# A change to a kernel

A Trainium2 kernel in raw Bass. Each change is traced through the code before it is run; then its result is given, and at the end why.

## The kernel

This version passes the check below.

~~~python
from contextlib import ExitStack
import numpy as np
import concourse.bass as bass
from concourse import mybir
F32 = mybir.dt.float32
F32R = mybir.dt.float32r
I32 = mybir.dt.int32
ALU = mybir.AluOpType
ACT = mybir.ActivationFunctionType
P = 128
QUAD = 32
QUADS = P // QUAD
LOOKED_UP_TABLES = [4, 6, 3, 7, 8, 5, 11, 12, 9, 15, 20, 21]
PLACES = [f for f in range(27) if f not in LOOKED_UP_TABLES] + LOOKED_UP_TABLES
LOOKED_UP = [*range(27 - len(LOOKED_UP_TABLES), 27)]
ROWS_K = 125
def runs(features):
    out = []
    for n, f in enumerate(features):
        if out and out[-1][1] + out[-1][2] == f:
            out[-1][2] += 1
        else:
            out.append([n, f, 1])
    return out
SLOTS = 7
MOVED_SLOTS = 3
K_SLOTS = SLOTS - MOVED_SLOTS
SHORT = QUADS * MOVED_SLOTS - 2
GAP = QUAD - SHORT
def laid_w1(W1, pair_rows):
    n_out, CTX_ROWS = W1.shape[1], (W1.shape[0] - len(pair_rows)) // 2
    laid = np.zeros((P, K_SLOTS, n_out), W1.dtype)
    row = 0
    for j in range(1, len(PLACES)):
        a, q = divmod(j + 1, QUADS)
        at = QUAD * q + (GAP if a < MOVED_SLOTS else 0)
        laid[at:at + j, a if a < MOVED_SLOTS else a - MOVED_SLOTS] = W1[pair_rows[row:row + j]]
        row += j
    for q in range(2):
        laid[QUAD * q + GAP:QUAD * q + GAP + CTX_ROWS, 0] = W1[row:row + CTX_ROWS]
        row += CTX_ROWS
    return laid.reshape(P, -1)
def build_tower(nc, ids, ids_looked_up, dense_ctx_t, tables, W1, b1, W2, b2, W3, out):
    batch, FEATS = ids.shape
    D = tables[0].shape[1]
    TILES = batch // P
    CTX = dense_ctx_t.shape[0]
    H1, H2 = W2.shape
    H1C, H2C = H1 // P, H2 // P
    assert SLOTS == (FEATS - 1 + 1) // QUADS + 1
    UNMOVED = K_SLOTS - 1
    assert QUADS * 2 * MOVED_SLOTS - 2 <= GAP
    FIRST_SLOT = [1, 1, 0, 0]
    CTX_ROWS = CTX // 2
    assert CTX_ROWS <= SHORT
    gathered_features = [f for f in range(FEATS) if f not in LOOKED_UP]
    FGROUPS = [gathered_features[n:n + 4] for n in range(0, len(gathered_features), 4)]
    NFG = len(FGROUPS)
    def group(t, g):
        return FGROUPS[g]
    def rows_gathered(t, g):
        return 16 * sum(len(group(i, g)) for i in range(t + 1))
    NK = len(LOOKED_UP)
    assert NFG == 4
    CHS = [tables[f].shape[0] // ROWS_K for f in LOOKED_UP]
    SIZES = sorted(set(CHS))
    SPRAY = 120
    EMB_RING = 3
    RING = 3
    EARLY = 2
    WARM = 4
    FILL = 2
    DVE_CHS = [ch - 1 for ch in CHS]
    SG = QUADS
    HALF = 2
    UNITS = 2
    GROUPS = P // SG // UNITS
    COLS = FEATS - 1
    WIDTH = HALF * COLS
    ROWS = QUAD * (HALF - 1) + COLS
    PITCH = HALF * QUAD
    assert WIDTH <= PITCH and GROUPS * PITCH * 4 <= 2 * 2048
    with ExitStack() as ctx:
        def sb(name, shape, dt=F32):
            return ctx.enter_context(nc.sbuf_tensor(name, shape, dt))
        def pb(name, shape):
            return ctx.enter_context(nc.psum_tensor(name, shape, F32))
        def sem(name):
            return ctx.enter_context(nc.semaphore(name))
        ids_sb = sb("ids_sb", [P, TILES, FEATS], I32)
        emb = sb("emb", [P, EMB_RING, sum(map(len, FGROUPS)), D])
        embT = sb("embT", [P, TILES, P, QUAD])
        table = sb("table", [P, RING, SIZES[-1], D])
        id_rows_r = sb("id_rows_r", [P, batch], F32R)
        pick = sb("pick", [P, NK], F32R)
        idrel = sb("idrel", [P, 2, batch])
        hi = sb("hi", [P, 2, SIZES[-1], D], F32R)
        lo = sb("lo", [P, 2, SIZES[-1], D], F32R)
        onehot = sb("onehot", [P, 2, SIZES[-1] * batch], F32R)
        base_i = sb("base_i", [P, 2], I32)
        base_f = sb("base_f", [P, 2])
        pairs = sb("pairs", [P, 2, SLOTS, P])
        w1_sb = sb("w1_sb", [P, K_SLOTS, H1])
        w2_sb = sb("w2_sb", [P, H1C, H2])
        w3_sb = sb("w3_sb", [P, H2C])
        b1_sb = sb("b1_sb", [P, H1C])
        b2_sb = sb("b2_sb", [P, H2C])
        h1T = sb("h1T", [P, 2, H1C, P])
        h2T = sb("h2T", [P, 2, H2C, P])
        y_sb = sb("y_sb", [P, TILES])
        ident = sb("ident", [P, P])
        blank = sb("blank", [P, P])
        warm = sb("warm", [P, 1])
        chunk = sb("chunk", [P, 2])
        near = sb("near", [P, batch])
        id_rows = sb("id_rows", [P, batch], I32)
        tr_ps = pb("tr_ps", [P, 2, 4, P])
        gram_ps = pb("gram_ps", [P, UNITS, GROUPS * PITCH])
        acc = pb("acc", [P, 2, 4 * P])
        ids_loaded = sem("ids_loaded")
        first_part_loaded = sem("first_part_loaded")
        table_loaded = [sem(f"table_loaded{r}") for r in range(RING)]
        gathered = [sem(f"gathered{g}") for g in range(NFG)]
        pads_zeroed = sem("pads_zeroed")
        blank_ready = sem("blank_ready")
        ident_zero = sem("ident_zero")
        ident_ready = sem("ident_ready")
        base_i_ready = sem("base_i_ready")
        base_f_ready = sem("base_f_ready")
        first_idrel_ready = sem("first_idrel_ready")
        idrel_ready = sem("idrel_ready")
        near_ready = sem("near_ready")
        chunk_ready = sem("chunk_ready")
        weights_loaded = sem("weights_loaded")
        w1_loaded = sem("w1_loaded")
        onehot_by_dve = sem("onehot_by_dve")
        onehot_by_act = sem("onehot_by_act")
        id_rows_loaded = sem("id_rows_loaded")
        id_rows_zeroed = sem("id_rows_zeroed")
        id_rows_ready = sem("id_rows_ready")
        pick_ready = sem("pick_ready")
        ids_spread = sem("ids_spread")
        hi_ready = sem("hi_ready")
        lo_ready = sem("lo_ready")
        looked_up = sem("looked_up")
        vectors_out = sem("vectors_out")
        transposed = sem("transposed")
        embT_by = [sem("embT_by_dve"), sem("embT_by_act")]
        gram_done = sem("gram_done")
        pairs_by_dve = sem("pairs_by_dve")
        pairs_by_act = sem("pairs_by_act")
        rows_moved = [sem("rows_moved0"), sem("rows_moved1")]
        pairs_zeroed = sem("pairs_zeroed")
        ctx_loaded = sem("ctx_loaded")
        h1_done = sem("h1_done")
        relu1_by_act = sem("relu1_by_act")
        relu1_by_dve = sem("relu1_by_dve")
        h2_done = sem("h2_done")
        relu2_by_act = sem("relu2_by_act")
        relu2_by_dve = sem("relu2_by_dve")
        y_done = sem("y_done")
        y_copied = sem("y_copied")
        stored = sem("stored")
        ORDER = [(t, g) for t in range(TILES) for g in range(NFG)]
        AT_LOOKUP = {2: ORDER[0], 4: ORDER[1], 5: ORDER[2], 7: ORDER[3], 8: ORDER[4], 9: ORDER[5], 10: ORDER[6]}
        def tr(t, groups):
            return [("transposes", t, g) for g in groups if (t, g) in ORDER[len(AT_LOOKUP):]]
        STEPS = tr(1, [3]) + [("gram", 0, 0), ("gram", 0, 1), ("gram", 1, 0)] + tr(2, [0]) + [("gram", 1, 1)] + tr(2, [1])
        STEPS += [("h1", 0, None)] + tr(2, [2, 3]) + [("h2", 0, None), ("gram", 2, 0), ("y", 0, None), ("gram", 2, 1)]
        STEPS += tr(3, [0]) + [("h1", 1, None)] + tr(3, [1, 2]) + [("h2", 1, None)] + tr(3, [3]) + [("y", 1, None)]
        t = TILES - 1
        STEPS += [("gram", t, 0), ("gram", t, 1), ("h1", t - 1, None), ("h1 unmoved slot", t, None), ("h2", t - 1, None),
                  ("h1", t, None), ("y", t - 1, None), ("h2", t, None), ("y", t, None)]
        MOVES = QUADS
        def parts(k):
            return [slice(0, CHS[k] // 2), slice(CHS[k] // 2, CHS[k])] if k < EARLY else [slice(0, CHS[k])]
        def parts_to(k):
            return k + min(k, EARLY)
        def one_hot(k, c):
            return onehot[0:ROWS_K, k % 2, batch * c:batch * (c + 1)]
        def spread_ps(k):
            return gram_ps[:, k % 2, 0:batch]
        def own(k):
            n = SIZES.index(CHS[k])
            return slice(n, n + 1)
        def tr_index(t, g):
            return t * NFG + g
        LAST = TILES - 1
        Y_AT = 3 * P
        def h1_ps(t, n):
            return acc[:, n // 2, P * (n % 2):P * (n % 2 + 1)] if t < LAST else gram_ps[:, n // 2, batch * (n % 2):batch * (n % 2) + P]
        def h2_ps(t, m):
            return tr_ps[:, m, 0, :] if t == LAST - 1 else acc[:, m, 2 * P:3 * P]
        def y_ps(t):
            return acc[:, 0, Y_AT + t:Y_AT + t + 1] if t < LAST - 1 else gram_ps[:, 0, t:t + 1]
        def h1_read(t, n):
            return H1C * t + (n + 1 if t == LAST else 2 * (n // 2 + 1))
        block = ctx.enter_context(nc.Block())
        @block.sync
        def _(sp):
            def load_table(k):
                f, r = LOOKED_UP[k], k % RING
                if k == EARLY:
                    sp.wait_ge(table_loaded[0], 16 * 2)
                if k >= RING:
                    sp.wait_ge(lo_ready, parts_to(k - RING + 1))
                src = tables[f].rearrange("(p c) d -> p c d", c=CHS[k])
                for n, c in enumerate(parts(k) if k == 0 else [slice(0, CHS[k])]):
                    landed = first_part_loaded if k == 0 and n == 0 else table_loaded[r]
                    sp.dma_start(table[0:SPRAY, r, c, :], src[0:SPRAY, c, :]).then_inc(landed, 16)
                    sp.dma_start(table[SPRAY:ROWS_K, r, c, :], src[SPRAY:, c, :]).then_inc(landed, 16)
            sp.dma_start(ids_sb[:, :, :], ids.rearrange("(p t) f -> p t f", t=TILES)).then_inc(ids_loaded, 16)
            for k in range(RING):
                load_table(k)
            def load_context(t):
                for q in range(2):
                    sp.dma_start(pairs[QUAD * q:QUAD * q + CTX_ROWS, t % 2, 0, :],
                                 dense_ctx_t[CTX_ROWS * q:CTX_ROWS * (q + 1), t, :]).then_inc(ctx_loaded, 16)
            sp.dma_start(b1_sb[:, :], b1).then_inc(weights_loaded, 16)
            sp.dma_start(b2_sb[:, :], b2).then_inc(weights_loaded, 16)
            sp.dma_start(w3_sb[:, :], W3).then_inc(weights_loaded, 16)
            for k in range(RING, NK):
                load_table(k)
            sp.dma_start(w1_sb[:, :, :], W1.rearrange("p (a n) -> p a n", a=K_SLOTS)).then_inc(w1_loaded, 16)
            sp.dma_start(w2_sb[:, :, :], W2.rearrange("(c k) n -> k c n", k=P)).then_inc(weights_loaded, 16)
            sp.wait_ge(pairs_zeroed, 1)
            load_context(0)
            load_context(1)
            for t in range(TILES):
                sp.wait_ge(ctx_loaded, 16 * 2 * min(t + 2, TILES))
                for q in range(QUADS):
                    sp.wait_ge(pairs_by_dve, QUADS * (UNITS * (t + 1) - 1) + q + 1)
                    sp.wait_ge(pairs_by_act, QUADS * (UNITS * (t + 1) - 1) + q + 1)
                    sp.dma_start(pairs[QUAD * q + GAP:QUAD * (q + 1), t % 2, MOVED_SLOTS:2 * MOVED_SLOTS, :],
                                 pairs[QUAD * q:QUAD * q + SHORT, t % 2, 0:MOVED_SLOTS, :]).then_inc(rows_moved[t % 2], 16)
                if t + 2 < TILES:
                    sp.wait_ge(rows_moved[t % 2], 16 * MOVES * (t // 2 + 1))
                    load_context(t + 2)
            sp.wait_ge(y_copied, 2)
            sp.dma_start(out.rearrange("(p t) o -> p (t o)", t=TILES), y_sb[:, :]).then_inc(stored, 16)
            sp.wait_ge(stored, 16)
        @block.gpsimd
        def _(pool):
            for n, ch in enumerate(SIZES):
                nc.gpsimd.iota(base_i[:, n:n + 1], pattern=[[0, 1]], base=0,
                               channel_multiplier=-ch).then_inc(base_i_ready, 1)
            nc.gpsimd.memset(ident[:, :], 0.0).then_inc(ident_zero, 1)
            pool.wait_ge(ident_zero, 1)
            nc.gpsimd.affine_select(out=ident[:, :], in_=ident[:, :], compare_op=ALU.not_equal, fill=1.0,
                                    base=0, pattern=[[-1, P]], channel_multiplier=1).then_inc(ident_ready, 1)
            pool.wait_ge(ids_loaded, 16)
            for t in range(TILES):
                for g in range(NFG):
                    if t > 0:
                        pool.wait_ge(gathered[g], rows_gathered(t - 1, g))
                    if t >= EMB_RING:
                        pool.wait_ge(transposed, tr_index(t - EMB_RING, g) + 1)
                    for f in group(t, g):
                        pool.indirect_dma_start(emb[:, t % EMB_RING, gathered_features.index(f), :], None, tables[f],
                                                bass.IndirectOffsetOnAxis(ids_sb[:, t, f:f + 1], 0),
                                                ).then_inc(gathered[g], 16)
        @block.tensor
        def _(pe):
            def transposes(t, g):
                n = tr_index(t, g)
                pe.wait_ge(gathered[g], rows_gathered(t, g))
                if n >= 2:
                    pe.wait_ge(embT_by[n % 2], n // 2)
                first = sum(map(len, FGROUPS[:g]))
                for k in range(len(group(t, g))):
                    last = nc.tensor.transpose(tr_ps[:, n % 2, k, :], emb[:, t % EMB_RING, first + k, :], ident[:, :])
                last.then_inc(transposed, 1)
            def spread_ids(k):
                if k == 2:
                    pe.wait_ge(first_idrel_ready, 1)
                if k >= 3:
                    pe.wait_ge(idrel_ready, k - 2)
                nc.tensor.matmul(spread_ps(k), pick[:, k:k + 1].broadcast_to([P, P]), id_rows_r[:, :],
                                 start=True, stop=True).then_inc(ids_spread, 1)
            def look_up(k):
                b = k % 2
                if k >= 2:
                    pe.wait_ge(vectors_out, k - 1)
                def high(c):
                    for n, part in enumerate(parts(k)):
                        if c == part.start:
                            pe.wait_ge(hi_ready, parts_to(k) + n + 1)
                    if c < DVE_CHS[k]:
                        pe.wait_ge(onehot_by_dve, sum(DVE_CHS[:k]) + c + 1)
                    else:
                        pe.wait_ge(onehot_by_act, k + 1)
                    return nc.tensor.matmul(acc[:, b, 0:batch], hi[0:ROWS_K, b, c, :], one_hot(k, c),
                                            start=(c == 0), stop=False)
                def low(c):
                    for n, part in enumerate(parts(k)):
                        if c == part.start:
                            pe.wait_ge(lo_ready, parts_to(k) + n + 1)
                    return nc.tensor.matmul(acc[:, b, 0:batch], lo[0:ROWS_K, b, c, :], one_hot(k, c),
                                            start=False, stop=(c == CHS[k] - 1))
                for part in (parts(k) if k == 0 else [slice(0, CHS[k])]):
                    for c in range(part.start, part.stop):
                        high(c)
                    for c in range(part.start, part.stop):
                        last = low(c)
                last.then_inc(looked_up, 1)
            def gram(t, n):
                if n == 0:
                    if t == 0:
                        pe.wait_ge(vectors_out, NK)
                    if t == 1:
                        pe.wait_ge(vectors_out, NK + 1)
                    pe.wait_ge(pads_zeroed, t + 1)
                    count = tr_index(t + 1, 0)
                    pe.wait_ge(embT_by[0], -(-count // 2))
                    pe.wait_ge(embT_by[1], count // 2)
                if t > 0:
                    pe.wait_ge(pairs_by_dve, QUADS * (UNITS * (t - 1) + n + 1))
                    pe.wait_ge(pairs_by_act, QUADS * (UNITS * (t - 1) + n + 1))
                vectors = embT[:, t, :, :].rearrange("d p f -> d (p f)")
                for g in range(GROUPS):
                    for s in range(0, SG, HALF):
                        p0 = SG * (GROUPS * n + g) + s
                        last = nc.tensor.matmul(gram_ps[QUAD * s:QUAD * s + ROWS, n, PITCH * g:PITCH * g + WIDTH],
                                                vectors[:, QUAD * p0:QUAD * p0 + ROWS], embT[:, t, p0:p0 + HALF, 1:FEATS],
                                                start=True, stop=True)
                last.then_inc(gram_done, 1)
            def h1(t, slots):
                pe.wait_ge(pairs_by_dve, QUADS * UNITS * (t + 1))
                pe.wait_ge(pairs_by_act, QUADS * UNITS * (t + 1))
                pe.wait_ge(w1_loaded, 16)
                for n in range(H1C):
                    for a in slots:
                        if n == 0 and a == 0:
                            pe.wait_ge(rows_moved[t % 2], 16 * MOVES * (t // 2 + 1))
                        last = nc.tensor.matmul(h1_ps(t, n),
                                                w1_sb[:, a, P * n:P * (n + 1)], pairs[:, t % 2, a + MOVED_SLOTS, :],
                                                start=(a == UNMOVED), stop=(a == UNMOVED - 1))
                    if a == UNMOVED - 1:
                        last.then_inc(h1_done, 1)
            def h2(t):
                pe.wait_ge(weights_loaded, 16 * 4)
                if t == LAST:
                    pe.wait_ge(relu1_by_act, 2 * t)
                    pe.wait_ge(relu1_by_dve, 2 * t)
                if t < LAST - 1:
                    pe.wait_ge(relu1_by_act, 2 * t + 2)
                for m in range(H2C):
                    for c in range(H1C):
                        if m == 0:
                            pe.wait_ge(relu1_by_act if c < 2 else relu1_by_dve, 2 * t + c % 2 + 1)
                        last = nc.tensor.matmul(h2_ps(t, m), w2_sb[:, c, P * m:P * (m + 1)], h1T[:, t % 2, c, :],
                                                start=(c == 0), stop=(c == H1C - 1))
                    last.then_inc(h2_done, 1)
            def y(t):
                if t == LAST - 1:
                    pe.wait_ge(relu1_by_act, 2 * TILES)
                for m in range(H2C):
                    pe.wait_ge((relu2_by_act, relu2_by_dve)[m], t + 1)
                    last = nc.tensor.matmul(y_ps(t), h2T[:, t % 2, m, :], w3_sb[:, m:m + 1],
                                            start=(m == 0), stop=(m == H2C - 1))
                last.then_inc(y_done, 1)
            pe.wait_ge(blank_ready, 1)
            for _ in range(WARM):
                nc.tensor.matmul(tr_ps[:, 1, 0, :], blank[:, :], blank[:, :], start=True, stop=True)
            nc.tensor.matmul(tr_ps[:, 1, 0, 0:P // 2], blank[:, :], blank[:, 0:P // 2], start=True, stop=True)
            pe.wait_ge(ident_ready, 1)
            pe.wait_ge(pick_ready, 1)
            pe.wait_ge(id_rows_ready, 1)
            spread_ids(0)
            spread_ids(1)
            for _ in range(FILL):
                nc.tensor.matmul(tr_ps[:, 1, 0, :], blank[:, :], blank[:, :], start=True, stop=True)
            nc.tensor.matmul(tr_ps[:, 1, 0, 0:P // 2], blank[:, :], blank[:, 0:P // 2], start=True, stop=True)
            for k in range(NK):
                if k in AT_LOOKUP:
                    transposes(*AT_LOOKUP[k])
                look_up(k)
                if k + 2 < NK:
                    spread_ids(k + 2)
            for kind, t, arg in STEPS:
                if kind == "transposes":
                    transposes(t, arg)
                elif kind == "gram":
                    gram(t, arg)
                elif kind == "h1 unmoved slot":
                    h1(t, [UNMOVED])
                elif kind == "h1":
                    h1(t, range(UNMOVED) if t == LAST else [UNMOVED, *range(UNMOVED)])
                elif kind == "h2":
                    h2(t)
                elif kind == "y":
                    y(t)
        def move_pairs(copy, t, n, q, quarters):
            a = FIRST_SLOT[q]
            for s in quarters:
                col = COLS * (s % HALF) + QUADS * a + q - 2
                c0 = (P // SG) * s + GROUPS * n
                src = gram_ps[QUAD * s:QUAD * s + FEATS - 1, n, :].rearrange("r (g c) -> r c g", c=PITCH)
                last = copy(pairs[QUAD * q:QUAD * q + FEATS - 1, t % 2, a:SLOTS, c0:c0 + GROUPS],
                            src[:, col:col + QUADS * (SLOTS - 1 - a) + 1:QUADS, :])
            return last
        def move_vectors(copy, t, g):
            for k, f, n in runs(group(t, g)):
                last = copy(embT[:, t, :, f:f + n],
                            tr_ps[:, tr_index(t, g) % 2, k:k + n, :].rearrange("d f p -> d p f"))
            return last
        @block.vector
        def _(dve):
            def transposes(t, g):
                if tr_index(t, g) % 2 == 0:
                    dve.wait_ge(transposed, tr_index(t, g) + 1)
                    move_vectors(nc.vector.tensor_copy, t, g).then_inc(embT_by[0], 1)
            nc.vector.memset(blank[:, :], 0.0).then_inc(blank_ready, 1)
            for n, ch in enumerate(SIZES):
                nc.vector.memset(chunk[:, n:n + 1], -float(ch - 1)).then_inc(chunk_ready, 1)
            nc.vector.memset(id_rows_r[:, :].bitcast(F32), 0.0).then_inc(id_rows_zeroed, 1)
            dve.wait_ge(base_i_ready, 2)
            nc.vector.tensor_copy(base_f[:, :], base_i[:, :]).then_inc(base_f_ready, 1)
            dve.wait_ge(ident_ready, 1)
            nc.vector.tensor_copy(pick[:, :], ident[:, 0:NK]).then_inc(pick_ready, 1)
            nc.vector.memset(embT[:, 0, :, FEATS:QUAD], 0.0).then_inc(pads_zeroed, 1)
            dve.wait_ge(id_rows_loaded, 16)
            dve.wait_ge(id_rows_zeroed, 1)
            nc.vector.tensor_copy(id_rows_r[0:NK, :], id_rows[0:NK]).then_inc(id_rows_ready, 1)
            dve.wait_ge(base_f_ready, 1)
            dve.wait_ge(ids_spread, 1)
            nc.vector.tensor_scalar(idrel[0:ROWS_K, 0, 0:batch], spread_ps(0)[0:ROWS_K, :], base_f[0:ROWS_K, own(0)], None,
                                    ALU.add).then_inc(first_idrel_ready, 1)
            for k in range(NK):
                r, b = k % RING, k % 2
                if k == 0:
                    dve.wait_ge(first_idrel_ready, 1)
                else:
                    dve.wait_ge(idrel_ready, k)
                if k >= 2:
                    dve.wait_ge(looked_up, k - 1)
                made = 0
                for n, c in enumerate(parts(k)):
                    upto = min(c.stop, DVE_CHS[k]) if k == 0 else DVE_CHS[k]
                    for one in range(made, upto):
                        nc.vector.tensor_scalar(one_hot(k, one), idrel[0:ROWS_K, b, 0:batch], float(one), None,
                                                ALU.is_equal).then_inc(onehot_by_dve, 1)
                    made = upto
                    dve.wait_ge(hi_ready, parts_to(k) + n + 1)
                    for c0 in range(c.start, c.stop, 2):
                        two = slice(c0, c0 + 2)
                        last = nc.vector.tensor_tensor(lo[0:ROWS_K, b, two, :], table[0:ROWS_K, r, two, :],
                                                       hi[0:ROWS_K, b, two, :], ALU.subtract)
                    last.then_inc(lo_ready, 1)
                if k - 1 in AT_LOOKUP:
                    transposes(*AT_LOOKUP[k - 1])
            if NK - 1 in AT_LOOKUP:
                transposes(*AT_LOOKUP[NK - 1])
            nc.vector.memset(pairs[:, :, 0, :], 0.0)
            nc.vector.memset(pairs[:, :, SLOTS - 1, :], 0.0).then_inc(pairs_zeroed, 1)
            for t in range(1, TILES):
                nc.vector.memset(embT[:, t, :, FEATS:QUAD], 0.0).then_inc(pads_zeroed, 1)
            for kind, t, arg in STEPS:
                if kind == "transposes":
                    transposes(t, arg)
                elif kind == "gram":
                    if t >= 2 and arg == 0:
                        dve.wait_ge(h1_done, H1C * (t - 1))
                    if t == 0 and arg == 0:
                        dve.wait_ge(pairs_zeroed, 1)
                    dve.wait_ge(gram_done, UNITS * t + arg + 1)
                    for q in range(QUADS):
                        move_pairs(nc.vector.tensor_copy, t, arg, q, (0, 1)).then_inc(pairs_by_dve, 1)
                elif kind == "h1":
                    dve.wait_ge(weights_loaded, 16 * 4)
                    for n in (2, 3):
                        dve.wait_ge(h1_done, h1_read(t, n))
                        nc.vector.tensor_scalar(h1T[:, t % 2, n, :], h1_ps(t, n), b1_sb[:, n:n + 1], 0.0,
                                                ALU.add, ALU.max).then_inc(relu1_by_dve, 1)
                elif kind == "h2":
                    dve.wait_ge(h2_done, 2 * t + 2)
                    nc.vector.tensor_scalar(h2T[:, t % 2, 1, :], h2_ps(t, 1), b2_sb[:, 1:2], 0.0,
                                            ALU.add, ALU.max).then_inc(relu2_by_dve, 1)
            dve.wait_ge(y_done, TILES)
            nc.vector.tensor_copy(y_sb[:, LAST - 1:TILES], gram_ps[:, 0, LAST - 1:TILES]).then_inc(y_copied, 1)
        @block.scalar
        def _(act):
            def transposes(t, g):
                if tr_index(t, g) % 2 == 1:
                    act.wait_ge(transposed, tr_index(t, g) + 1)
                    move_vectors(nc.scalar.copy, t, g).then_inc(embT_by[1], 1)
            def vectors(k):
                act.wait_ge(looked_up, k + 1)
                src = acc[:, k % 2, 0:batch].rearrange("d (t p) -> d t p", p=P)
                for tiles in ([slice(0, TILES)] if k < NK - 1 else [slice(0, 1), slice(1, TILES)]):
                    nc.scalar.copy(embT[:, tiles, :, LOOKED_UP[k]], src[:, tiles, :]).then_inc(vectors_out, 1)
            act.dma_start(id_rows[0:NK], ids_looked_up).then_inc(id_rows_loaded, 16)
            act.wait_ge(chunk_ready, 2)
            nc.scalar.activation(warm[:, :], chunk[:, 0:1], ACT.Square)
            act.wait_ge(base_f_ready, 1)
            for k in range(NK):
                r, b = k % RING, k % 2
                if k >= 2:
                    act.wait_ge(looked_up, k - 1)
                if k >= 1:
                    act.wait_ge(ids_spread, k + 1)
                    nc.scalar.activation(idrel[0:ROWS_K, b, 0:batch], spread_ps(k)[0:ROWS_K, :],
                                         ACT.Identity, bias=base_f[0:ROWS_K, own(k)]).then_inc(idrel_ready, 1)
                for n, c in enumerate(parts(k)):
                    if k == 0 and n == 0:
                        act.wait_ge(first_part_loaded, 16 * 2)
                    else:
                        act.wait_ge(table_loaded[r], 16 * 2 * (k // RING + 1))
                    nc.scalar.copy(hi[0:ROWS_K, b, c, :], table[0:ROWS_K, r, c, :]).then_inc(hi_ready, 1)
                    if n == 0:
                        if k == 0:
                            act.wait_ge(first_idrel_ready, 1)
                        else:
                            act.wait_ge(idrel_ready, k)
                        nc.scalar.activation(near[0:ROWS_K, 0:batch], idrel[0:ROWS_K, b, 0:batch], ACT.Square,
                                             bias=chunk[0:ROWS_K, own(k)]).then_inc(near_ready, 1)
                    if n == (0 if k == 0 else len(parts(k)) - 1):
                        act.wait_ge(near_ready, k + 1)
                        nc.scalar.activation(one_hot(k, CHS[k] - 1), near[0:ROWS_K, 0:batch], ACT.Relu,
                                             bias=1.0, scale=-1.0).then_inc(onehot_by_act, 1)
                if k >= 1:
                    vectors(k - 1)
                if k - 1 in AT_LOOKUP:
                    transposes(*AT_LOOKUP[k - 1])
            if NK - 1 in AT_LOOKUP:
                transposes(*AT_LOOKUP[NK - 1])
            vectors(NK - 1)
            for kind, t, arg in STEPS:
                if kind == "transposes":
                    transposes(t, arg)
                elif kind == "gram":
                    if t >= 2 and arg == 0:
                        act.wait_ge(h1_done, H1C * (t - 1))
                    if t == 0 and arg == 0:
                        act.wait_ge(pairs_zeroed, 1)
                    act.wait_ge(gram_done, UNITS * t + arg + 1)
                    for q in range(QUADS):
                        move_pairs(nc.scalar.copy, t, arg, q, (2, 3)).then_inc(pairs_by_act, 1)
                elif kind == "h1":
                    act.wait_ge(weights_loaded, 16 * 4)
                    for n in (0, 1):
                        act.wait_ge(h1_done, h1_read(t, n))
                        nc.scalar.activation(h1T[:, t % 2, n, :], h1_ps(t, n), ACT.Relu,
                                             bias=b1_sb[:, n:n + 1]).then_inc(relu1_by_act, 1)
                elif kind == "h2":
                    act.wait_ge(h2_done, 2 * t + 1)
                    nc.scalar.activation(h2T[:, t % 2, 0, :], h2_ps(t, 0), ACT.Relu,
                                         bias=b2_sb[:, 0:1]).then_inc(relu2_by_act, 1)
            act.wait_ge(y_done, LAST - 1)
            nc.scalar.copy(y_sb[:, 0:LAST - 1], acc[:, 0, Y_AT:Y_AT + LAST - 1]).then_inc(y_copied, 1)
def kernel(**inputs):
    import numpy as np
    import concourse.bacc as bacc
    from concourse.bass_utils import run_bass_kernel_spmd
    ids, ctx = inputs["ids"][:, PLACES], inputs["dense_ctx"]
    tiles = ids.shape[0] // P
    by_group = ids.reshape(QUADS, P // QUADS, tiles, -1).transpose(1, 0, 2, 3).reshape(P, tiles, -1)
    places = [(PLACES[i], PLACES[j]) for j in range(len(PLACES)) for i in range(j)]
    pair_rows = [max(ij) * (max(ij) - 1) // 2 + min(ij) for ij in places]
    laid = {
        "ids": by_group.reshape(ids.shape),
        "ids_looked_up": by_group[:, :, LOOKED_UP].transpose(2, 1, 0).reshape(-1, ids.shape[0]),
        "ctx_t": ctx.reshape(P, tiles, -1).transpose(2, 1, 0),
        "W1": laid_w1(inputs["W_top1"], pair_rows),
        "b1": inputs["b_top1"].reshape(-1, P).T,
        "W2": inputs["W_top2"],
        "b2": inputs["b_top2"].reshape(-1, P).T,
        "W3": inputs["W_top3"].reshape(-1, P).T,
    }
    feats = ids.shape[1]
    for f in range(feats):
        laid[f"tbl_{f}"] = inputs[f"tbl_{PLACES[f]}"]
    nc = bacc.Bacc("TRN2", target_bir_lowering=False, num_devices=1)
    arrays, aps = {}, {}
    for name, a in laid.items():
        a = np.ascontiguousarray(a)
        arrays[f"in_{name}"] = a
        aps[name] = nc.dram_tensor(f"in_{name}", a.shape, mybir.dt.from_np(a.dtype), kind="ExternalInput").ap()
    out = nc.dram_tensor("out_y", (ids.shape[0], 1), F32, kind="ExternalOutput").ap()
    build_tower(nc, aps["ids"], aps["ids_looked_up"], aps["ctx_t"], [aps[f"tbl_{f}"] for f in range(feats)],
                aps["W1"], aps["b1"], aps["W2"], aps["b2"], aps["W3"], out)
    r = run_bass_kernel_spmd(nc, [arrays], core_ids=[0])
    return r.results[0]["out_y"]
~~~

## The check

Each version is built for the chip and then run in the instruction-level simulator with its race detector on. The run must end, and the outputs must be finite and agree with the reference within bounds. A version can fail by a data race, a semaphore race, a deadlock, NaN or inf, wrong values, a read of memory that it has not written, or a refusal by the build. The simulator fills memory that was never written with NaN and refuses most reads of bytes that still belong to an earlier tile.

## Change 1, to the kernel above

~~~diff
--- before.py
+++ after.py
@@ -106,8 +106,8 @@
         b1_sb = sb("b1_sb", [P, H1C])
         b2_sb = sb("b2_sb", [P, H2C])
         h1T = sb("h1T", [P, 2, H1C, P])
-        h2T = sb("h2T", [P, 2, H2C, P])
-        y_sb = sb("y_sb", [P, TILES])
+        h2T = sb("h2T", [P, TILES, H2C, P])
+        y_sb = sb("y_sb", [1, batch])
         ident = sb("ident", [P, P])
         blank = sb("blank", [P, P])
         warm = sb("warm", [P, 1])
@@ -159,15 +159,16 @@
         relu2_by_act = sem("relu2_by_act")
         relu2_by_dve = sem("relu2_by_dve")
         y_done = sem("y_done")
-        y_copied = sem("y_copied")
+        y_copied_by_act = sem("y_copied_by_act")
+        y_copied_by_dve = sem("y_copied_by_dve")
         stored = sem("stored")
         ORDER = [(t, g) for t in range(TILES) for g in range(NFG)]
         AT_LOOKUP = {2: ORDER[0], 4: ORDER[1], 5: ORDER[2], 7: ORDER[3], 8: ORDER[4], 9: ORDER[5], 10: ORDER[6]}
         def tr(t, groups):
             return [("transposes", t, g) for g in groups if (t, g) in ORDER[len(AT_LOOKUP):]]
-        STEPS = tr(1, [3]) + [("gram", 0, 0), ("gram", 0, 1), ("gram", 1, 0)] + tr(2, [0]) + [("gram", 1, 1)] + tr(2, [1])
-        STEPS += [("h1", 0, None)] + tr(2, [2, 3]) + [("h2", 0, None), ("gram", 2, 0), ("y", 0, None), ("gram", 2, 1)]
-        STEPS += tr(3, [0]) + [("h1", 1, None)] + tr(3, [1, 2]) + [("h2", 1, None)] + tr(3, [3]) + [("y", 1, None)]
+        STEPS = tr(1, [3]) + [("gram", 0, 0), ("gram", 0, 1)] + tr(2, [0]) + [("gram", 1, 0)] + tr(2, [1]) + [("gram", 1, 1)]
+        STEPS += tr(2, [2]) + [("h1", 0, None)] + tr(2, [3]) + [("h2", 0, None), ("gram", 2, 0)] + tr(3, [0]) + [("gram", 2, 1)]
+        STEPS += [("h1", 1, None)] + tr(3, [1, 2]) + [("h2", 1, None)] + tr(3, [3])
         t = TILES - 1
         STEPS += [("gram", t, 0), ("gram", t, 1), ("h1", t - 1, None), ("h1 unmoved slot", t, None), ("h2", t - 1, None),
                   ("h1", t, None), ("y", t - 1, None), ("h2", t, None), ("y", t, None)]
@@ -186,13 +187,12 @@
         def tr_index(t, g):
             return t * NFG + g
         LAST = TILES - 1
-        Y_AT = 3 * P
         def h1_ps(t, n):
             return acc[:, n // 2, P * (n % 2):P * (n % 2 + 1)] if t < LAST else gram_ps[:, n // 2, batch * (n % 2):batch * (n % 2) + P]
         def h2_ps(t, m):
             return tr_ps[:, m, 0, :] if t == LAST - 1 else acc[:, m, 2 * P:3 * P]
         def y_ps(t):
-            return acc[:, 0, Y_AT + t:Y_AT + t + 1] if t < LAST - 1 else gram_ps[:, 0, t:t + 1]
+            return tr_ps[QUAD * t:QUAD * t + 1, 0 if t < LAST else 1, 1, :]
         def h1_read(t, n):
             return H1C * t + (n + 1 if t == LAST else 2 * (n // 2 + 1))
         block = ctx.enter_context(nc.Block())
@@ -236,9 +236,12 @@
                 if t + 2 < TILES:
                     sp.wait_ge(rows_moved[t % 2], 16 * MOVES * (t // 2 + 1))
                     load_context(t + 2)
-            sp.wait_ge(y_copied, 2)
-            sp.dma_start(out.rearrange("(p t) o -> p (t o)", t=TILES), y_sb[:, :]).then_inc(stored, 16)
-            sp.wait_ge(stored, 16)
+            y_out = out.rearrange("n o -> o n")
+            sp.wait_ge(y_copied_by_act, 1)
+            sp.dma_start(y_out[:, 0:P * LAST], y_sb[:, 0:P * LAST]).then_inc(stored, 16)
+            sp.wait_ge(y_copied_by_dve, 1)
+            sp.dma_start(y_out[:, P * LAST:], y_sb[:, P * LAST:]).then_inc(stored, 16)
+            sp.wait_ge(stored, 16 * 2)
         @block.gpsimd
         def _(pool):
             for n, ch in enumerate(SIZES):
@@ -255,7 +258,12 @@
                         pool.wait_ge(gathered[g], rows_gathered(t - 1, g))
                     if t >= EMB_RING:
                         pool.wait_ge(transposed, tr_index(t - EMB_RING, g) + 1)
+                    if t == LAST:
+                        pool.wait_ge(*[(looked_up, NK), (gram_done, UNITS), (gram_done, 2 * UNITS), (h1_done, H1C)][g])
                     for f in group(t, g):
+                        n = t * len(gathered_features) + gathered_features.index(f)
+                        if n >= 8 and n % 2 == 0 and t < LAST:
+                            pool.wait_ge(onehot_by_dve, min(23 * n // 10 - 13, sum(DVE_CHS)))
                         pool.indirect_dma_start(emb[:, t % EMB_RING, gathered_features.index(f), :], None, tables[f],
                                                 bass.IndirectOffsetOnAxis(ids_sb[:, t, f:f + 1], 0),
                                                 ).then_inc(gathered[g], 16)
@@ -345,19 +353,20 @@
                 if t < LAST - 1:
                     pe.wait_ge(relu1_by_act, 2 * t + 2)
                 for m in range(H2C):
+                    if t > 0:
+                        pe.wait_ge((relu2_by_act, relu2_by_dve)[m], t)
                     for c in range(H1C):
                         if m == 0:
                             pe.wait_ge(relu1_by_act if c < 2 else relu1_by_dve, 2 * t + c % 2 + 1)
                         last = nc.tensor.matmul(h2_ps(t, m), w2_sb[:, c, P * m:P * (m + 1)], h1T[:, t % 2, c, :],
                                                 start=(c == 0), stop=(c == H1C - 1))
                     last.then_inc(h2_done, 1)
-            def y(t):
-                if t == LAST - 1:
-                    pe.wait_ge(relu1_by_act, 2 * TILES)
+            def y(tiles):
                 for m in range(H2C):
-                    pe.wait_ge((relu2_by_act, relu2_by_dve)[m], t + 1)
-                    last = nc.tensor.matmul(y_ps(t), h2T[:, t % 2, m, :], w3_sb[:, m:m + 1],
-                                            start=(m == 0), stop=(m == H2C - 1))
+                    pe.wait_ge((relu2_by_act, relu2_by_dve)[m], tiles[-1] + 1)
+                    for t in tiles:
+                        last = nc.tensor.matmul(y_ps(t), w3_sb[:, m:m + 1], h2T[:, t, m, :],
+                                                start=(m == 0), stop=(m == H2C - 1))
                 last.then_inc(y_done, 1)
             pe.wait_ge(blank_ready, 1)
             for _ in range(WARM):
@@ -389,7 +398,7 @@
                 elif kind == "h2":
                     h2(t)
                 elif kind == "y":
-                    y(t)
+                    y([t] if t == LAST else range(LAST))
         def move_pairs(copy, t, n, q, quarters):
             a = FIRST_SLOT[q]
             for s in quarters:
@@ -474,10 +483,10 @@
                                                 ALU.add, ALU.max).then_inc(relu1_by_dve, 1)
                 elif kind == "h2":
                     dve.wait_ge(h2_done, 2 * t + 2)
-                    nc.vector.tensor_scalar(h2T[:, t % 2, 1, :], h2_ps(t, 1), b2_sb[:, 1:2], 0.0,
+                    nc.vector.tensor_scalar(h2T[:, t, 1, :], h2_ps(t, 1), b2_sb[:, 1:2], 0.0,
                                             ALU.add, ALU.max).then_inc(relu2_by_dve, 1)
-            dve.wait_ge(y_done, TILES)
-            nc.vector.tensor_copy(y_sb[:, LAST - 1:TILES], gram_ps[:, 0, LAST - 1:TILES]).then_inc(y_copied, 1)
+            dve.wait_ge(y_done, 2)
+            nc.vector.tensor_copy(y_sb[:, P * LAST:], y_ps(LAST)).then_inc(y_copied_by_dve, 1)
         @block.scalar
         def _(act):
             def transposes(t, g):
@@ -544,23 +553,26 @@
                                              bias=b1_sb[:, n:n + 1]).then_inc(relu1_by_act, 1)
                 elif kind == "h2":
                     act.wait_ge(h2_done, 2 * t + 1)
-                    nc.scalar.activation(h2T[:, t % 2, 0, :], h2_ps(t, 0), ACT.Relu,
+                    nc.scalar.activation(h2T[:, t, 0, :], h2_ps(t, 0), ACT.Relu,
                                          bias=b2_sb[:, 0:1]).then_inc(relu2_by_act, 1)
-            act.wait_ge(y_done, LAST - 1)
-            nc.scalar.copy(y_sb[:, 0:LAST - 1], acc[:, 0, Y_AT:Y_AT + LAST - 1]).then_inc(y_copied, 1)
+                elif kind == "y" and t < LAST:
+                    act.wait_ge(y_done, 1)
+                    for i in range(LAST):
+                        last = nc.scalar.copy(y_sb[:, P * i:P * (i + 1)], y_ps(i))
+                    last.then_inc(y_copied_by_act, 1)
 def kernel(**inputs):
     import numpy as np
     import concourse.bacc as bacc
     from concourse.bass_utils import run_bass_kernel_spmd
     ids, ctx = inputs["ids"][:, PLACES], inputs["dense_ctx"]
     tiles = ids.shape[0] // P
-    by_group = ids.reshape(QUADS, P // QUADS, tiles, -1).transpose(1, 0, 2, 3).reshape(P, tiles, -1)
+    by_group = ids.reshape(tiles, QUADS, P // QUADS, -1).transpose(2, 1, 0, 3).reshape(P, tiles, -1)
     places = [(PLACES[i], PLACES[j]) for j in range(len(PLACES)) for i in range(j)]
     pair_rows = [max(ij) * (max(ij) - 1) // 2 + min(ij) for ij in places]
     laid = {
         "ids": by_group.reshape(ids.shape),
         "ids_looked_up": by_group[:, :, LOOKED_UP].transpose(2, 1, 0).reshape(-1, ids.shape[0]),
-        "ctx_t": ctx.reshape(P, tiles, -1).transpose(2, 1, 0),
+        "ctx_t": ctx.reshape(tiles, P, -1).transpose(2, 0, 1),
         "W1": laid_w1(inputs["W_top1"], pair_rows),
         "b1": inputs["b_top1"].reshape(-1, P).T,
         "W2": inputs["W_top2"],
~~~

### Trace

1. Hunks in order.
   - `h2T` is indexed by tile, and `y_sb` becomes `[1, batch]`.
   - `y_copied` splits into `y_copied_by_act` and `y_copied_by_dve`.
   - `STEPS` is reordered: grams and transposes interleave, and `("y",0)` and `("y",1)` vanish.
   - `Y_AT` goes, and `y_ps(t)` becomes one row of `tr_ps` at partition 32t.
   - SP stores in two DMAs.
   - Pool gets pacing waits on `looked_up`, `gram_done`, `h1_done` and `onehot_by_dve`.
   - `h2` waits on `relu2_*` for t > 0. `y(tiles)` swaps its operands.
   - The final copies change on DVE and ACT.
   - The host layouts of ids and context change.

2. Layout. Does output order still match? Row p = 4r+q of tile t now holds sample 128t+32q+r. Gram takes `p0 = SG*(GROUPS*n+g)+s`, so q = s and r = 16n+g, and it lands in column `32*s + 16n + g`. That is 32q+r. Context is `ctx.reshape(tiles, P, -1).transpose(2, 0, 1)`, so column 32q+r of tile t is the same sample. The store writes `y_sb[:, P*t + c]` to row 128t+c. Both sides agree. `ids_looked_up` comes from the same array.

3. The y matmul. `w3_sb[:, m:m+1]` is stationary (K=128, M=1) and `h2T[:, t, m, :]` is moving (N=128), so the output is [1,128]. Outputs start at partitions 0, 32, 64 (bank 0) and 96 (bank 1). The Trainium skill's TensorE page allows output starts at 0/32/64/96. For m=0 three groups open in one bank before m=1 continues them. Would a later `start=True` clear an earlier group's bits? The PSUM page gives the zero region as bank × quadrants written. Each group has its own quadrant, so the sums survive.

4. Overlap with h2(2), which uses `tr_ps[:, m, 0, :]`. y(0..2) writes bank 0 at column block 1. Its m=0 part waits `relu2_by_act >= 3`, so ACT has finished bank 0. Its m=1 part waits `relu2_by_dve >= 3`, so DVE has finished bank 1 before y([3]) writes there. ACT reads bank 0 after `y_done >= 1` while PE runs h2(3) in `acc`; y([3]) writes bank 1. DVE reads bank 1 after `y_done >= 2`. Transposes are out of `tr_ps` by then: gram(3,0) waited 8 on each `embT_by`. This closes.

5. Tail order. PE runs h1(3), y(0..2), h2(3), y([3]). ACT runs relu1(3), waits `y_done` 1, makes three copies, then relu2(3). y(0..2) needs only relu2 of tile 2, so there is no cycle. ACT is a FIFO and the increment rides on the last copy. SP waits 1 on each copied semaphore, and finally `stored` 32, the full total of both DMAs. The two halves of `y_sb` are disjoint and both written.

6. `STEPS` by hand: tr13, g00, g01, tr20, g10, tr21, g11, tr22, h1 0, tr23, h2 0, g20, tr30, g21, h1 1, tr31, tr32, h2 1, tr33, g30, g31, h1 2, unmoved 3, h2 2, h1 3, y, h2 3, y. All of `ORDER[7:]` appears once and in order. g10 waits `pairs_by_*` 4; g20 waits 12, from g10; g21 waits 16, from g11; g30 waits 20. DVE for g20 waits `h1_done` 4, from h1 0, earlier on PE; for g30 it waits 8, from h1 1, also earlier. tr20 (n=8) waits `embT_by[0] >= 4`; tr23 (n=11) waits `embT_by[1] >= 5`. PE, DVE and ACT walk the same list. No cycle.

7. Pool waits. For t=3 the groups wait `looked_up` 12, `gram_done` 2, `gram_done` 4, `h1_done` 4. tr30 sits after all lookups, tr31 and tr32 after g11, and tr33 after h1 0. Those producers need only tiles 0 to 2. None of these waits needs a later gather.

8. One-hot pacing. Group sizes are 4, 4, 4, 3. The largest thresholds before a transpose are 10 for (0,2) at lookup 5, 19 for (0,3) at 7, 28 for (1,0) at 8, 37 for (1,1) at 9, 46 for (1,2) at 10. When PE stands before look_up(K), `looked_up` is K, so DVE can finish the one-hots of table K+1 before it blocks. At K=9 that covers eleven tables, and 37 needs about 3.4 chunks each. The table sizes are not printed. For later n the `min` caps at the full count, reached without tile 2. With sizes near 1000 rows (8 chunks, 7 by DVE) 77 are available. This is unlikely to block.

9. Removed y(0) and y(1). They waited `relu2_*`, which also cleared `acc` before the next h1. h2(0) is read at `acc[:, m, 256:384]`; the next write of those bytes is h2(1), whose new `pe.wait_ge((relu2_by_act, relu2_by_dve)[m], t)` waits 1. h2(3) waits 3. The bytes close.

10. The bank question. h1(1) writes `acc[:, 0, 0:256]` and bank 1 likewise, the same banks that relu2(0) reads. Between h2(0) and h1(1) PE waits on `embT_by` 6, `pairs_by_*` 16 and `rows_moved[1]` 64, and all of those increments precede relu2(0) on ACT and DVE. So no semaphore orders these disjoint columns. For h1(2), ACT is ordered through tr33 (`embT_by[1] >= 8`), but DVE's relu2(1) is not. The skill's PSUM page makes a collision an access at the same time. Between h2(0) and h1(1) stand two grams of 32 fp32 matmuls and a transpose group; DVE and ACT read one 128-column tile right after h2. An actual overlap would need a stall of both grams' length. It remains a risk if the detector demands order by bank rather than by bytes.

11. h1T parity: relu1(2) overwrites slot 0 after `h1_done` of tile 2, and PE issued h2(0) long before, completing in order. h1(3) in `gram_ps` uses four separate banks and waits `pairs_by_*` 32. Removing y from `gram_ps` only removes a conflict.

12. Space: `h2T` grows by 2 KiB and `y_sb` by about 2 KiB. With an 8-chunk largest table the sum is near 187 KiB of about 208, so it fits.

13. Operands: ACT and DVE read fp32 PSUM at partitions 0, 32, 64 and 96 and write partition 0 of SBUF. Start partitions are multiples of 32 and the count is one. The DMA is contiguous on both sides.

14. Weighing. Values, bytes and progress close. The riskiest new access is h1(1) into the `acc` banks that relu2(0) reads. Its bytes are disjoint, the later rewrite is closed by the new `relu2` wait in `h2`, and in time two grams separate them. The forecast is a pass, with a bank-ordering complaint as the main alternative.

Verdict before the run: it passes the check (chance of passing: 70 in 100).

### Result

The version failed with a data race.

~~~text
PsumBankConflict: PSUM bank conflict (core 0): PE WRITE(acc) and the earlier Activation READ(acc) both use PSUM bank 6, partitions 0-31, and nothing orders them: the earlier instruction is Activation instruction #105 and engine PE is only synchronized with Activation instructions through #104.
Prior Instruction I-1814 : ACT Activation wait:S[h2_done]>=1 out=[dt.float32@h2T_set:[[1024, 128], [1, 128]]] in=[dt.float32@acc_set+256:[[1024, 128], [1, 128]], dt.float32@b2_sb_set:[[2, 128], [1, 1]], 1, 0] func=ActivationFunctionType.Relu  update:S[relu2_by_act]++1
Current Instruction I-1092 :  PE Matmult wait:S[w1_loaded]>=16 out=[dt.float32@acc_set:[[1024, 128], [1, 128]]] in=[dt.float32@pairs_set+1664:[[1792, 128], [1, 128]], dt.float32@w1_sb_set+1536:[[2048, 128], [1, 128]]] start_tensor_calc=True stop_tensor_calc=False tile_size=(128, 128) tile_position=(0, 0) 
~~~

## Trying a fix

Step 10 found this fault. I-1092 is `h1(1)` writing `acc` in bank 6; I-1814 is `relu2(0)`, Activation #105, against PE's #104. Dropping `y(0)` and `y(1)` removed the order. A repair supplies both `relu2_*` waits in `h1`, covering bank 7 and `h1(2)` too.

~~~diff
--- before.py
+++ after.py
@@ -334,4 +334,7 @@
                 last.then_inc(gram_done, 1)
             def h1(t, slots):
+                if 0 < t < LAST:
+                    pe.wait_ge(relu2_by_act, t)
+                    pe.wait_ge(relu2_by_dve, t)
                 pe.wait_ge(pairs_by_dve, QUADS * UNITS * (t + 1))
                 pe.wait_ge(pairs_by_act, QUADS * UNITS * (t + 1))
~~~

Before `h1(1)` and `h1(2)` overwrite either `acc` bank, counts 1 and 2 show that ACT and DVE have finished the previous tile's `h2` reads. In `STEPS`, each `h2` precedes the next `h1` on all engines, so no cycle arises. `h1(3)` uses `gram_ps` and needs no such wait. A later fault in the `tr_ps` rows of `y` is the main remaining risk, and a small one. Chance of passing: 88 in 100.

The patched version passed the check.

The run confirms the repair of both reported and inferred gaps as one patch (it was not run on a chip); neither `h1(2)` nor bank 7 was tested alone. It cures the fault, with slight excess: the first write to bank 6 also waits for DVE, which reads bank 7. The try's sentence on `STEPS` has one exception: PE runs `h1 unmoved slot` of tile 3 before `h2(2)`, but that step skips the new waits, so no cycle follows. The `relu2_*` wait kept in `h2` is now redundant.

## Why change 1 failed

The rule that decides is order by bank × quadrant, whichever columns are used; the Trainium skill's PSUM page states it. In the first kernel the `relu2_*` waits of `y(0)` and `y(1)` stood on PE before `h1(1)` and `h1(2)` and ordered both readers.

That page makes a collision on a chip two accesses at the same time. In the failing version no semaphore forbids that; two grams lie between, so whether a chip would meet it is unclear (not run on a chip).

The trace in hindsight. Step 10 wrote "no semaphore orders these disjoint columns". It then argued that an overlap would need a stall of both grams' length, and step 14, which still called it the riskiest access, forecast a pass because "in time two grams separate them". Both let elapsed time and disjoint bytes stand for order. The rule to guard by bank × quadrant, with step 10's own wait counts, already gave the failure.

Step 9 closed only bytes: `h2(1)` does wait for 1, but `h1(1)` writes the bank earlier.

Step 10 also listed `rows_moved[1]` 64 among the waits before `h1(1)`. That wait stands at `a == 0`, after the blamed matmul of slot 3. Its increments also come from DMAs, so they are not increments that precede relu2(0) "on ACT and DVE"; only the `pairs_by_*` counts that release those DMAs are.

The same step's second gap is real: DVE's relu2(1) is not ordered before `h1(2)`. `embT_by[0]` 8 comes from tr32 and `pairs_by_dve` 24 from gram (2,1), both before it on DVE. The patched version closes this with `pe.wait_ge(relu2_by_dve, t)` at t = 2.

To carry over. When a consumer step such as `y(0)` is moved or dropped, list the waits it carried and check that any two accesses by different engines to one PSUM bank × quadrant, reads and writes alike and at any columns, are still ordered. Here that means each PE write after the last ACT or DVE read. Time in between is not an order.
